# A change to a kernel

A Trainium2 kernel in raw Bass. Each change is traced through the code before it is run; then its result is given, and at the end why.

## The inputs

From the reference program:

~~~python
kernel_name = 'mk_xattn_seq_d2_seqx_r2_f3b50f'
~~~

The reference program's inputs, by name, type and shape:

~~~text
x: float32 [16, 512, 512]
ctx_1024: float32 [16, 77, 512]
mask_Bx1xSxS2_fk0: float32 [16, 1, 512, 77]
mask_1xS2_bf0: bool [1, 77]
L0_xattn_Wq: float32 [512, 512]
L0_xattn_bq: float32 [512]
L0_xattn_Wk: float32 [512, 512]
L0_xattn_bk: float32 [512]
L0_xattn_Wv: float32 [512, 512]
L0_xattn_bv: float32 [512]
L0_xattn_Wo: float32 [512, 512]
L0_xattn_bo: float32 [512]
L0_xattn_gamma: float32 [512]
L0_xattn_beta: float32 [512]
L1_xattn_m_norm_w: float32 [512]
L1_xattn_in_proj_w: float32 [512, 2320]
L1_xattn_conv_w: float32 [1280, 4]
L1_xattn_conv_b: float32 [1280]
L1_xattn_dt_bias: float32 [16]
L1_xattn_A_log: float32 [16]
L1_xattn_D_skip: float32 [16]
L1_xattn_gnorm_w: float32 [1024]
L1_xattn_out_proj_w: float32 [1024, 512]
L1_xattn_ca_ln_w: float32 [512]
L1_xattn_ca_ln_b: float32 [512]
L1_xattn_Wq: float32 [512, 512]
L1_xattn_Wk: float32 [512, 512]
L1_xattn_Wv: float32 [512, 512]
L1_xattn_Wo: float32 [512, 512]
~~~

## The kernel

This version passes the check below. Parts that the changes do not touch are left out, as marked.

~~~python
from contextlib import ExitStack
import concourse.bass as bass
from concourse import mybir
F32 = mybir.dt.float32
F32R = mybir.dt.float32r
U8 = mybir.dt.uint8
ALU = mybir.AluOpType
ACT = mybir.ActivationFunctionType
AX_X = mybir.AxisListType.X
P = 128
D = 512
KT = D // P
S = 512
TQ = S // P
C = 77
H0, HD0 = 16, 32
H1, HD1 = 8, 64
HPT = P // HD0
DI = 1024
MI = DI // P
HM = 16
NS = 128
CONVD = DI + 2 * NS
TAPS = 4
EPS = 1e-5
CLAMP = 50.0
MASKED = -1.0e9
KV_TILE = 112
DT_COLS = 64
ENGINES = ("tensor", "scalar", "vector", "gpsimd", "sync")
class Region:
    def __init__(self, nc, ctx, name, rows, lags, tables=None):
        self.tables = tables
        self.spare = ctx.enter_context(nc.sbuf_tensor(f"{name}_spare", [1, TQ], F32))
        self.nc, self.ctx, self.name, self.rows, self.lags = nc, ctx, name, rows, lags
        self.queue = {e: [] for e in ENGINES}
        self.count = {}
        self.step = {}
# ... lines 39 to 45 stand in the diff
            raised = dma or f"{stage}_{engine}"
            self.count[raised] = self.count.get(raised, 0) + 1
            self.step[raised] = 16 if dma else 1
            for n in [done] if isinstance(done, str) else (done or []):
                assert n not in self.named, n
                self.named[n] = (raised, self.count[raised])
                self.placed[n] = (stage, self.places)
            if dma:
                self.placed[dma] = (stage, self.places)
                self.named[dma] = (raised, self.count[raised])
        self.queue[engine].append((stage, build, list(after), raised, apart, first, self.places))
    def emit(self):
# ... lines 58 to 67 left out
        def turn(eng, q, t, stages):
            waited, base = {}, {}
            for stage, build, after, raised, apart, first, _ in q:
# ... lines 71 to 73 left out
                if first:
                    first(eng)
                for a in after:
# ... lines 77 to 79 left out
                        base[s] = t * per[s] if isinstance(t, int) else eng.snap(t * per[s])
                    ahead = (1 + shift - self.lags[stage]) * per[s] + k * self.step[s]
                    if waited.get(s, -10 ** 9) >= ahead:
# ... lines 83 to 89 stand in the diff
                    ins.then_inc(sem[raised], self.step[raised])
        def program(name):
            def body(eng):
# ... lines 93 to 108 left out
                if name == "sync":
                    for s in per:
                        if self.step[s] == 16:
                            eng.wait_ge(sem[s], (self.rows + 1) * per[s])
# ... lines 113 to 118 left out
def interleave(order, **steps):
    for c in order.replace(" ", ""):
        next(steps[c], None)
    for c, g in steps.items():
        rest = sum(1 for _ in g)
        assert rest == 0, (c, rest)
# ... lines 125 to 128 left out
def row(b, n=1):
    return slice(b, b + n) if isinstance(b, int) else bass.ds(b, n)
# ... lines 131 to 134 left out
def root_guess(r, stage, v, y, after, tag):
    r.put(stage, "scalar", lambda e, b: e.activation(y, v, ACT.Ln), after=after, done=f"{tag}_ln")
    r.put(stage, "scalar", lambda e, b: e.activation(y, y, ACT.Exp, scale=-0.5), after=[f"{tag}_ln"], done=f"{tag}_0")
def root_refine(r, stage, v, y, t, tag):
    steps = (lambda e, b: e.tensor_tensor(t, y, y, ALU.mult),
             lambda e, b: e.tensor_tensor(t, t, v, ALU.mult),
             lambda e, b: e.tensor_scalar(t, t, -0.5, 1.5, ALU.mult, ALU.add),
             lambda e, b: e.tensor_tensor(y, y, t, ALU.mult))
    for n, op in enumerate(steps):
        r.put(stage, "vector", op, after=[f"{tag}_{n}"], done=f"{tag}_{n + 1}" if n < 3 else tag)
def keys_values(nc, a, scratch):
    with ExitStack() as ctx:
        def sb(name, shape, dt=F32):
            return ctx.enter_context(nc.sbuf_tensor(f"kv_{name}", shape, dt))
        rows = a["ctxT"].shape[1] // KV_TILE
# ... lines 150 to 152 left out
        bk, bv = sb("bk", [P, KT]), sb("bv", [P, D])
# ... lines 154 to 159 left out
        ps = ctx.enter_context(nc.psum_tensor("kv_ps", [P, 8, 512], F32))
# ... lines 161 to 203 left out
def layer0(nc, a, scratch, rows):
    with ExitStack() as ctx:
        def sb(name, shape, dt=F32):
            return ctx.enter_context(nc.sbuf_tensor(f"l0_{name}", shape, dt))
        wq, wo = ([sb(f"{n}{h}", [P, KT, D], F32R) for h in "hl"] for n in ("wq", "wo"))
        bq, bo, gamma, beta = sb("bq", [P, KT]), sb("bo", [P, D]), sb("gamma", [P, D]), sb("beta", [P, D])
        ones = sb("ones", [C, HD0])
        x_in = sb("x_in", [P, KT, S])
        xs = [sb(f"x{h}", [P, KT, S], F32R) for h in "hl"]
        qs = [sb(f"q{h}", [P, KT, S], F32R) for h in "hl"]
        kp = [sb(f"k{h}", [P, H0, C], F32R) for h in "hl"]
        v = sb("v", [C, D])
# ... lines 216 to 225 stand in the diff
        var, rstd, tmp = sb("var", [P, TQ]), sb("rstd", [P, TQ]), sb("tmp", [P, TQ])
        ms, rms, rinv, tmp2 = sb("ms", [P, TQ]), sb("rms", [P, TQ]), sb("rinv", [P, TQ]), sb("tmp2", [P, TQ])
        ps = ctx.enter_context(nc.psum_tensor("l0_ps", [P, 8, 512], F32))
        with ExitStack() as c2:
            w = Region(nc, c2, "l0w", 1, {"W": 0})
            put = lambda *p, **k: w.put("W", *p, **k)
            split_weights(w, [("wq", a["Wq0"].rearrange("(k p) n -> p k n", p=P), x_in, wq, HD0 ** -0.5, None),
                              ("wo", a["Wo0"].rearrange("(k p) n -> p k n", p=P), y, wo, 1.0, None)])
            put("sync", lambda e, b: e.dma_start(bq[:], tiles(a["bq0"]), allow_slow_non_contiguous=True), dma="bq")
            put("scalar", lambda e, b: e.dma_start(bo[:], spread(a["bo0"])), dma="bo")
            put("scalar", lambda e, b: e.dma_start(gamma[:], spread(a["gamma0"])), dma="gamma")
            put("scalar", lambda e, b: e.dma_start(beta[:], spread(a["beta0"])), dma="beta")
            put("gpsimd", lambda e, b: e.memset(ones[:], 1.0), done="ones")
            put("gpsimd", lambda e, b: e.memset(kp[0][:].bitcast(F32), 0.0), done="kz0")
            put("gpsimd", lambda e, b: e.memset(kp[1][:].bitcast(F32), 0.0), done="kz1")
# ... lines 241 to 247 stand in the diff
                    after=[("xl3", -1)], dma="x_in")
                for k in range(KT):
                    put("scalar" if k % 2 else "vector",
                        (lambda e, b, k=k: e.activation(xs[0][:, k, :], x_in[:, k, :], ACT.Copy)) if k % 2 else
                        (lambda e, b, k=k: e.tensor_copy(xs[0][:, k, :], x_in[:, k, :])),
                        after=["x_in", ("q3", -1)], done=f"xh{k}")
# ... lines 254 to 261 stand in the diff
                        dst = kp[n][j * HD0:(j + 1) * HD0, :, :].bitcast(F32).rearrange("p (m j) t -> p m j t", j=HPT)[:, :, j, :]
# ... lines 263 to 268 stand in the diff
                    for k in range(KT):
                        put("tensor", lambda e, b, m=m, k=k: mm3(e, ps[:, m, :], [w_[:, k, m * P:(m + 1) * P] for w_ in wq],
                            [x_[:, k, :] for x_ in xs], k == 0, k == KT - 1),
                            after=[f"xl{k}", f"xh{k}", (f"mul{12 + m}", -1)], done=f"q{m}" if k == KT - 1 else None)
                    put("scalar", lambda e, b, m=m: e.activation(qs[0][:, m, :], ps[:, m, :], ACT.Identity, bias=bq[:, m:m + 1]),
                        after=[f"q{m}", (f"S{4 * m + 3}", -1)], done=f"qh{m}")
                    put("vector", lambda e, b, m=m: e.scalar_tensor_tensor(out=qs[1][:, m, :], in0=ps[:, m, :], scalar=bq[:, m:m + 1],
                        in1=qs[0][:, m, :].bitcast(F32), op0=ALU.add, op1=ALU.subtract), after=[f"qh{m}"], done=f"ql{m}")
                    yield
                for h in range(H0):
                    m = h // HPT
                    free = f"ql{h}" if h < 4 else f"mul{h - 4}"
                    keys = [f"kp{n}{j}" for n in range(2) for j in range(HPT)] if h == 0 else []
                    put("tensor", lambda e, b, h=h, m=m: mm3(e, ps[0:C, h % 4, :], [k_[:, h, :] for k_ in kp], [q_[:, m, :] for q_ in qs]),
                        after=[f"ql{m}", free] + keys, done=f"S{h}")
                    put("vector", lambda e, b, h=h: e.tensor_tensor(sc[:, h % 4, :], ps[0:C, h % 4, :], mf[:], ALU.mult),
                        after=[f"S{h}", "mf", f"exp{h - 4}" if h >= 4 else (f"exp{12 + h}", -1)], done=f"mul{h}")
                    put("vector", lambda e, b, h=h: e.tensor_scalar(sc[:, h % 4, :], sc[:, h % 4, :], CLAMP, -CLAMP, ALU.min, ALU.max),
                        after=[f"mul{h}"], done=f"clip{h}")
                    put("scalar", lambda e, b, h=h: e.activation(pt[:, h, :], sc[:, h % 4, :], ACT.Exp),
                        after=[f"clip{h}", (f"pv{m}", -1)], done=f"exp{h}")
# ... lines 290 to 352 stand in the diff
        n = src.shape[2]
        w.put("W", "sync", lambda e, b, src=src, raw=raw, n=n: e.dma_start(raw[:, :, 0:n] if raw.shape[2] != n else raw[:], src), dma=name)
        for k in range(src.shape[1]):
            w.put("W", "vector", lambda e, b, k=k, raw=raw, n=n, number=number, column=column: e.tensor_scalar(
                raw[:, k, 0:n], raw[:, k, 0:n], number, None if column is None else column[:, k:k + 1],
                ALU.mult, ALU.bypass if column is None else ALU.mult),
                after=[name] + ([] if column is None else ["columns"]), done=f"{name}_s{k}")
# ... lines 360 to 363 left out
def mamba(nc, a, scratch, rows):
    XC, BC, CC, DC = DI, 2 * DI, 2 * DI + NS, 2 * DI + 2 * NS
    NCONV = CONVD // P
    with ExitStack() as ctx:
        def sb(name, shape, dt=F32):
            return ctx.enter_context(nc.sbuf_tensor(f"mb_{name}", shape, dt))
        wi = [sb(f"wi{h}", [P, KT, DC + P], F32R) for h in "hl"]
# ... lines 371 to 378 stand in the diff
        d1 = sb("d1", [P, S])
        ps = ctx.enter_context(nc.psum_tensor("mb_ps", [P, 8, 512], F32))
        with ExitStack() as c2:
            raw = c2.enter_context(nc.sbuf_tensor("mb_raw", [P, KT, DC + HM], F32))
            nw, gw = c2.enter_context(nc.sbuf_tensor("mb_nw", [P, KT], F32)), c2.enter_context(nc.sbuf_tensor("mb_gw", [P, MI], F32))
            sel_f = c2.enter_context(nc.sbuf_tensor("mb_self", [P, HM], F32))
            w = Region(nc, c2, "mbw", 1, {"W": 0})
# ... lines 386 to 391 left out
            for k in range(KT):
                again = slice(DC + 32, DC + 32 + HM)
                put("scalar", lambda e, b, k=k: e.activation(wi[0][:, k, again], raw[:, k, DC:DC + HM], ACT.Copy), after=[f"wi_s{k}", "wz1"], done=f"dh{k}")
                put("vector", lambda e, b, k=k: e.tensor_tensor(wi[1][:, k, again], raw[:, k, DC:DC + HM], wi[0][:, k, again].bitcast(F32), ALU.subtract),
                    after=[f"dh{k}"], done=f"dl{k}")
            put("sync", lambda e, b: e.dma_start(wo[:], a["Wout"].rearrange("(k p) n -> p k n", p=P)), dma="wo")
            for k in range(MI):
# ... lines 399 to 405 stand in the diff
                put("scalar", lambda e, b, j=j: e.dma_start(skip[j * 64:(j + 1) * 64, :], a["skip"].rearrange("(m j) -> j m", j=2)[j:j + 1, :].broadcast_to([64, MI]),
                    allow_slow_non_contiguous=True), dma=f"skip{j}")
# ... lines 408 to 410 left out
            put("vector", lambda e, b: e.memset(ones[:], 1.0))
# ... lines 412 to 417 left out
            put("scalar", lambda e, b: e.activation(sel[:], sel_f[:], ACT.Copy), after=["sel0", "sel1"])
            put("scalar", lambda e, b: e.activation(selp[:].rearrange("p m (j d) -> p (m j) d", j=2), sel_f[:].unsqueeze(2).broadcast_to([P, HM, 64]), ACT.Copy),
                after=["sel0", "sel1"])
            for n, at in enumerate((0, 32)):
                put("scalar", lambda e, b, at=at: e.activation(am[at:at + HM, :], am[at:at + HM, :], ACT.Exp), after=[f"am{n}"], done=f"ae{n}")
                put("vector", lambda e, b, at=at: e.tensor_scalar(am[at:at + HM, :], am[at:at + HM, :], -1.0, None, ALU.mult), after=[f"ae{n}"])
            w.emit()
# ... lines 425 to 431 stand in the diff
        u, sq, ssq = sb("u", [P, MI, S]), sb("sq", [P, S]), sb("ssq", [P, S])
        bt, ct, bk, g = sb("bt", [P, S]), sb("ct", [P, S]), sb("bk", [P, TQ, P]), sb("g", [P, S])
        v, ex, ul = sb("v", [P, S]), sb("ex", [P, S]), sb("ul", [P, S])
        dec2, pre2 = sb("dec2", [P, S], F32R), sb("pre2", [P, S], F32R)
        dtT, dg, dl = sb("dtT", [P, TQ, HM]), sb("dg", [HM, TQ, HM]), sb("dl", [P, TQ, HM])
        o, so = sb("o", [P, 2, D]), sb("so", [P, TQ])
        starts, ends = slice(0, S, P), slice(P - 1, S, P)
        with ExitStack() as c2:
# ... lines 440 to 444 left out
            def convolve(put, tag, bank, j, ring, free):
# ... lines 446 to 448 left out
                for k in reversed(range(last)):
                    n = last - k
                    put("vector", lambda e, b, k=k, n=n: e.scalar_tensor_tensor(out=cv[:, ring, n:S], in0=ps[:, bank, 0:S - n], scalar=cw[:, j, k:k + 1],
                        in1=cv[:, ring, n:S], op0=ALU.mult, op1=ALU.add), after=[f"{tag}_t{k + 1}"], done=f"{tag}_t{k}")
            def prepare():
                put = lambda *p, **k: r.put("A", *p, **k)
                put("sync", lambda e, b: e.dma_start(ri[:], scratch["rinv"][row(b)].rearrange("b p q -> (b p) q")), after=[("ys3", -1)], dma="ri")
                for q in range(TQ):
                    put("sync", lambda e, b, q=q: e.dma_start(y[:, q % 2, :], scratch["y"][row(b), :, q, :].rearrange("b p d -> (b p) d")),
# ... lines 458 to 464 stand in the diff
                    src = ps[:, q % 2, :].rearrange("p (k t) -> p k t", k=KT)
                    put("scalar", lambda e, b, cols=cols, src=src: e.activation(yt[0][:, :, cols], src, ACT.Copy), after=[f"yt{q}", ("z7", -1)], done=f"yh{q}")
                    put("vector", lambda e, b, cols=cols, src=src: e.tensor_tensor(yt[1][:, :, cols], src, yt[0][:, :, cols].bitcast(F32), ALU.subtract),
                        after=[f"yh{q}"], done=f"yl{q}")
                    if q % 2:
                        yield
                project(put, "dt", 2, DC, ["yl3", ("xp7", -1), ("dl", -1)])
                put("vector", lambda e, b: e.tensor_scalar(v[:], ps[:, 2, :], dtb[:, 0:1], None, ALU.add), after=["dt", ("dlm", -1)], done="v")
                put("vector", lambda e, b: e.scalar_tensor_tensor(out=ex[:], in0=v[:], scalar=-1.0, in1=v[:], op0=ALU.mult, op1=ALU.min), after=["v", ("dec", -1), ("d1", -1)], done="na")
                put("scalar", lambda e, b: e.activation(ex[:], ex[:], ACT.Exp), after=["na"], done="e",
                    first=lambda e: e.preload_act_table_set("natural_log_exp_and_others"))
# ... lines 476 to 482 left out
                for n, (tag, col, dst) in enumerate((("C", CC, ct), ("B", BC, bt))):
# ... lines 484 to 487 left out
                    yield
                put("vector", lambda e, b: e.tensor_copy(d1[:, starts], ex[:, starts]), after=["dec"], done="d1")
                put("vector", lambda e, b: e.memset(ex[:, starts], 0.0), after=["d1"], done="dec0")
                put("vector", lambda e, b: e.tensor_copy(dec2[:], ex[:]), after=["dec0", ("L15", -1)], done="dech")
                put("vector", lambda e, b: e.tensor_tensor(dec2[32:64, :], ex[32:64, :], dec2[32:64, :].bitcast(F32), ALU.subtract), after=["dech"], done="dec2")
                put("vector", lambda e, b: e.tensor_tensor_scan(ul[:], ex[:], d1[:], 0.0, ALU.mult, ALU.add), after=["dec0"], done="pre")
                put("vector", lambda e, b: e.tensor_copy(pre2[:], ul[:]), after=["pre", ("Pb7", -1)], done="preh")
# ... lines 495 to 501 stand in the diff
                put("vector", lambda e, b: e.tensor_copy(dtT[:], ps[:, 2, 0:TQ * HM].rearrange("p (c h) -> p c h", c=TQ)), after=["dlm", ("xp7", -1)], done="dtT")
                put("vector", lambda e, b: e.tensor_copy(dl[:], ps[:, 2, TQ * HM:2 * TQ * HM].rearrange("p (c h) -> p c h", c=TQ)), after=["dlm", ("H7", -1)], done="dl")
                for c in range(TQ):
# ... lines 505 to 511 stand in the diff
                yield
# ... lines 513 to 556 stand in the diff
                            put("vector", lambda e, b, c=c, j=j, m=m, cols=cols: e.scalar_tensor_tensor(out=hs[:, c, cols], in0=hs[:, c - 1, cols],
# ... lines 558 to 586 stand in the diff
                    for k in range(MI):
                        put("tensor", lambda e, b, q=q, k=k: e.matmul(ps[:, 5 + q % 2, :], u[:, k, q * P:(q + 1) * P], wo[:, k, :], start=(k == 0), stop=(k == MI - 1)),
                            after=["u7", "w7", "t7", f"oc{q - 2}" if q >= 2 else "w7"], done=f"o{q}" if k == MI - 1 else None)
                    put("scalar", lambda e, b, q=q: e.activation(o[:, q % 2, :], ps[:, 5 + q % 2, :], ACT.Copy),
                        after=[f"o{q}", f"o_out{q - 2}" if q >= 2 else (f"o_out{q + 2}", -1)], done=f"oc{q}")
# ... lines 592 to 603 stand in the diff
        def sb(name, shape, dt=F32):
            return ctx.enter_context(nc.sbuf_tensor(f"l1_{name}", shape, dt))
        wq, wo = ([sb(f"{n}{h}", [P, KT, D], F32R) for h in "hl"] for n in ("wq", "wo"))
        qb = sb("qb", [P, KT])
        eye = sb("eye", [P, P])
        keep, neg = sb("keep", [P, C]), sb("neg", [P, C])
        o_in, y_in, ss = sb("o_in", [P, TQ, D]), sb("y_in", [P, TQ, D]), sb("ss", [P, TQ])
# ... lines 611 to 618 left out
        pt = sb("pt", [C, H1, S])
        cs = [sb(f"c{h}", [P, KT, S], F32R) for h in "hl"]
        ot = sb("ot", [P, TQ, D])
        vu, ru, t1 = sb("vu", [P, TQ]), sb("ru", [P, TQ]), sb("t1", [P, TQ])
        st, mv = sb("st", [P, TQ, 6]), sb("mv", [P, TQ, 2])
        var, rstd, t2 = sb("var", [P, TQ]), sb("rstd", [P, TQ]), sb("t2", [P, TQ])
        ps = ctx.enter_context(nc.psum_tensor("l1_ps", [P, 8, 512], F32))
# ... lines 626 to 648 left out
        with ExitStack() as c2:
            r = Region(nc, c2, "l1", rows, {"A": 0, "B": 1}, "natural_log_exp_and_others")
            def attend():
# ... lines 652 to 711 left out
                def normalise(q):
                    put("vector", lambda e, b: e.tensor_reduce(sm[:, q, :], sc[:, q, :, :], AX_X, ALU.add), after=[f"e{q}"], done=f"sm{q}")
                    put("vector", lambda e, b: e.reciprocal(rs[:, q, :], sm[:, q, :]), after=[f"sm{q}", (f"nm{q}", -1)], done=f"rs{q}")
                    put("gpsimd", lambda e, b: e.tensor_tensor(sc[:, q, :, :], sc[:, q, :, :], rs[:, q, :].unsqueeze(2).broadcast_to([P, H1, C]), ALU.mult),
                        after=[f"rs{q}"], done=f"nm{q}")
# ... lines 717 to 749 left out
def build(nc, a, out):
    rows = a["x"].shape[0]
# ... lines 752 to 754 left out
    scratch = {n: nc.dram_tensor(f"scratch_{n}", s, F32).ap() for n, s in shapes.items()}
# ... lines 756 to 759 left out
def kernel(**inputs):
# ... lines 761 to 764 left out
    l0, l1 = (lambda n: get(f"L0_xattn_{n}")), (lambda n: get(f"L1_xattn_{n}"))
# ... lines 766 to 784 left out
~~~

## The check

Each version is built for the chip and then run in the instruction-level simulator with its race detector on. The run must end, and the outputs must be finite and agree with the reference within bounds. A version can fail by a data race, a semaphore race, a deadlock, NaN or inf, wrong values, a read of memory that it has not written, or a refusal by the build. The simulator fills memory that was never written with NaN and refuses most reads of bytes that still belong to an earlier tile.

## Change 1, to the kernel above

~~~diff
--- before.py
+++ after.py
@@ -39,7 +39,7 @@
         self.named = {}
         self.placed = {}
         self.places = 0
-    def put(self, stage, engine, build, after=(), done=None, dma=None, apart=False, first=None):
+    def put(self, stage, engine, build, after=(), done=None, dma=None, apart=None, first=None):
         raised = None
         self.places += 1
         if done or dma:
@@ -83,7 +83,7 @@
                         continue
                     waited[s] = ahead
                     eng.wait_ge(sem[s], base[s] + ahead)
-                if apart is not False:
+                if apart is not None:
                     eng.memset(self.spare[:, apart:apart + 1], 0.0)
                 ins = build(eng, b)
                 if raised:
@@ -216,10 +216,11 @@
         m_in, mf = sb("m_in", [C, S]), sb("mf", [C, S])
         sc = sb("sc", [C, 4, S])
         pt = sb("pt", [C, H0, S])
-        lg, rd, nr = sb("lg", [P, S]), sb("rd", [P, S]), sb("nr", [P, S])
-        cn = sb("cn", [P, S])
+        lg, rd, nr = sb("lg", [P, 2, S]), sb("rd", [P, 2, S]), sb("nr", [P, 2, S])
+        cn = sb("cn", [P, 2, S])
         cs = [sb(f"c{h}", [P, KT, S], F32R) for h in "hl"]
         xb = sb("xb", [P, TQ, D])
+        res = sb("res", [P, TQ, D])
         y = sb("y", [P, TQ, D])
         sq = sb("sq", [P, D])
         st, mv = sb("st", [P, TQ, 6]), sb("mv", [P, TQ, 2])
@@ -241,7 +242,7 @@
             put("vector", lambda e, b: e.tensor_scalar(bq[:], bq[:], HD0 ** -0.5, None, ALU.mult), after=["bq"], done="bqs")
             w.emit()
         with ExitStack() as c2:
-            r = Region(nc, c2, "l0", rows, {"X": 0, "A": 1, "B": 2}, "natural_log_exp_and_others")
+            r = Region(nc, c2, "l0", rows, {"X": 0, "K": 0, "V": 1, "A": 1, "B": 2, "C": 3, "R": 4}, "natural_log_exp_and_others")
             def load_split():
                 put = lambda *p, **k: r.put("X", *p, **k)
                 put("sync", lambda e, b: e.dma_start(x_in[:], a["xT"].rearrange("b (k p) t -> b p k t", p=P)[row(b)].rearrange("b p k t -> (b p) k t")),
@@ -254,8 +255,8 @@
                     put("gpsimd", lambda e, b, k=k: e.tensor_tensor(xs[1][:, k, :], x_in[:, k, :], xs[0][:, k, :].bitcast(F32), ALU.subtract),
                         after=[f"xh{k}", ("q3", -1)], done=f"xl{k}")
                 yield
-            def scores():
-                put = lambda *p, **k: r.put("A", *p, **k)
+            def load_keys():
+                put = lambda *p, **k: r.put("K", *p, **k)
                 for n, s in enumerate(("k0h", "k0l")):
                     for j in range(HPT):
                         src = scratch[s].rearrange("m p t -> p m t")[j * HD0:(j + 1) * HD0]
@@ -263,6 +264,16 @@
                         put("sync", lambda e, b, src=src, dst=dst: e.dma_start(dst, src[:, :, row(b * C, C)]),
                             after=[(f"S{H0 - 1}", -1)], dma=f"kp{n}{j}")
                 put("sync", lambda e, b: e.dma_start(m_in[:], a["maskT"][row(b)].rearrange("b c t -> (b c) t")), after=[("mf", -1)], dma="m_in")
+                yield
+            def load_values():
+                put = lambda *p, **k: r.put("V", *p, **k)
+                put("sync", lambda e, b: e.dma_start(v[:], scratch["v0"][row(b * C, C), :]), after=[("pv3", -1)], dma="v")
+                yield
+                put("sync", lambda e, b: e.dma_start(xb[:], a["x"].rearrange("b (q p) d -> b p q d", p=P)[row(b)].rearrange("b p q d -> (b p) q d")),
+                    after=[("r3", -1)], dma="x_tok")
+                yield
+            def scores():
+                put = lambda *p, **k: r.put("A", *p, **k)
                 put("vector", lambda e, b: e.tensor_scalar(mf[:], m_in[:], 0.5, 0.5, ALU.mult, ALU.add),
                     after=["m_in", (f"mul{H0 - 1}", -1)], done="mf")
                 for m in range(KT):
@@ -290,63 +301,70 @@
                     yield
             def values_out():
                 put = lambda *p, **k: r.put("B", *p, **k)
-                put("sync", lambda e, b: e.dma_start(v[:], scratch["v0"][row(b * C, C), :]), after=[("pv3", -1)], dma="v")
-                put("sync", lambda e, b: e.dma_start(xb[:], a["x"].rearrange("b (q p) d -> b p q d", p=P)[row(b)].rearrange("b p q d -> (b p) q d")),
-                    after=[("r3", -1)], dma="x_tok")
-                for m in range(KT):
+                def banks(m):
+                    return 4 + 2 * (m % 2)
+                def weigh_values(m):
+                    free = [f"cn{m - 2}"] if m >= 2 else [("r2", -1), ("r3", -1), (f"cn{m + 2}", -1)]
                     for j in range(HPT):
                         h = HPT * m + j
-                        put("tensor", lambda e, b, j=j, h=h: e.matmul(ps[j * HD0:(j + 1) * HD0, 4, :], v[:, h * HD0:(h + 1) * HD0], pt[:, h, :], start=True, stop=True),
-                            after=["v", f"exp{h}", f"cn{m - 1}" if m else ("cn3", -1)])
+                        put("tensor", lambda e, b, j=j, h=h: e.matmul(ps[j * HD0:(j + 1) * HD0, banks(m), :], v[:, h * HD0:(h + 1) * HD0], pt[:, h, :], start=True, stop=True),
+                            after=["v", f"exp{h}"] + free)
                     for j in range(HPT):
                         h = HPT * m + j
-                        put("tensor", lambda e, b, j=j, h=h: e.matmul(ps[j * HD0:(j + 1) * HD0, 5, :], ones[:], pt[:, h, :], start=True, stop=True),
+                        put("tensor", lambda e, b, j=j, h=h: e.matmul(ps[j * HD0:(j + 1) * HD0, banks(m) + 1, :], ones[:], pt[:, h, :], start=True, stop=True),
                             done=f"pv{m}" if j == HPT - 1 else None)
-                    put("scalar", lambda e, b: e.activation(lg[:], ps[:, 5, :], ACT.Ln), after=[f"pv{m}"], done=f"lg{m}")
-                    put("scalar", lambda e, b: e.activation(rd[:], lg[:], ACT.Exp, scale=-1.0),
-                        after=[f"lg{m}", f"nr{m - 1}" if m else ("nr3", -1)], done=f"rd{m}")
-                    yield
-                    put("vector", lambda e, b: e.tensor_tensor(nr[:], ps[:, 5, :], rd[:], ALU.mult), after=[f"rd{m}"], done=f"sg{m}")
-                    put("vector", lambda e, b: e.scalar_tensor_tensor(out=nr[:], in0=nr[:], scalar=2.0, in1=rd[:], op0=ALU.subtract, op1=ALU.mult),
+                    put("scalar", lambda e, b: e.activation(lg[:, m % 2, :], ps[:, banks(m) + 1, :], ACT.Ln), after=[f"pv{m}"], done=f"lg{m}")
+                    put("scalar", lambda e, b: e.activation(rd[:, m % 2, :], lg[:, m % 2, :], ACT.Exp, scale=-1.0),
+                        after=[f"lg{m}", f"nr{m - 2}" if m >= 2 else (f"nr{m + 2}", -1)], done=f"rd{m}")
+                def divide(m):
+                    put("vector", lambda e, b: e.tensor_tensor(nr[:, m % 2, :], ps[:, banks(m) + 1, :], rd[:, m % 2, :], ALU.mult), after=[f"rd{m}", f"cn{m - 2}" if m >= 2 else (f"cn{m + 2}", -1)], done=f"sg{m}")
+                    put("vector", lambda e, b: e.scalar_tensor_tensor(out=nr[:, m % 2, :], in0=nr[:, m % 2, :], scalar=2.0, in1=rd[:, m % 2, :], op0=ALU.subtract, op1=ALU.mult),
                         after=[f"sg{m}"], done=f"nr{m}")
-                    put("vector", lambda e, b: e.scalar_tensor_tensor(out=cn[:], in0=ps[:, 4, :], scalar=-1.0, in1=nr[:], op0=ALU.mult, op1=ALU.mult),
-                        after=[f"nr{m}", f"cl{m - 1}" if m else ("cl3", -1)], done=f"cn{m}")
-                    put("scalar", lambda e, b, m=m: e.activation(cs[0][:, m, :], cn[:], ACT.Copy), after=[f"cn{m}", ("o3", -1)], done=f"ch{m}")
-                    put("gpsimd", lambda e, b, m=m: e.tensor_tensor(cs[1][:, m, :], cn[:], cs[0][:, m, :].bitcast(F32), ALU.subtract),
+                    put("vector", lambda e, b: e.scalar_tensor_tensor(out=cn[:, m % 2, :], in0=ps[:, banks(m), :], scalar=-1.0, in1=nr[:, m % 2, :], op0=ALU.mult, op1=ALU.mult),
+                        after=[f"nr{m}", f"cl{m - 2}" if m >= 2 else (f"cl{m + 2}", -1)], done=f"cn{m}")
+                    put("scalar", lambda e, b: e.activation(cs[0][:, m, :], cn[:, m % 2, :], ACT.Copy), after=[f"cn{m}", ("o3", -1)], done=f"ch{m}")
+                    put("gpsimd", lambda e, b: e.tensor_tensor(cs[1][:, m, :], cn[:, m % 2, :], cs[0][:, m, :].bitcast(F32), ALU.subtract),
                         after=[f"ch{m}"], done=f"cl{m}")
-                    put("gpsimd", lambda e, b, m=m: e.tensor_tensor(xb[:, m, :], xb[:, m, :], bo[:], ALU.add), after=["x_tok"], done=f"xb{m}")
+                    put("gpsimd", lambda e, b: e.tensor_tensor(xb[:, m, :], xb[:, m, :], bo[:], ALU.add), after=["x_tok"], done=f"xb{m}")
+                for step in ((weigh_values, 0), (weigh_values, 1), (divide, 0), (weigh_values, 2), (divide, 1), (weigh_values, 3), (divide, 2), (divide, 3)):
+                    step[0](step[1])
                     yield
                 for q in range(TQ):
                     for k in range(KT):
                         put("tensor", lambda e, b, q=q, k=k: mm3(e, ps[:, 6 + q % 2, :], [c_[:, k, q * P:(q + 1) * P] for c_ in cs],
                             [w_[:, k, :] for w_ in wo], k == 0, k == KT - 1),
-                            after=["cl3", f"r{q - 2}" if q >= 2 else (f"r{q + 2}", -1)], done=f"o{q}" if k == KT - 1 else None)
-                    put("vector", lambda e, b, q=q: e.tensor_tensor(y[:, q, :], ps[:, 6 + q % 2, :], xb[:, q, :], ALU.add),
-                        after=[f"o{q}", f"xb{q}", ("y_out", -1), (f"sq{q}", -1)], done=f"r{q}")
-                    put("vector", lambda e, b, q=q: e.bn_stats(st[:, q, :], y[:, q, :]), after=[f"r{q}"], done=f"st{q}")
+                            after=[f"ch{k}", f"cl{k}", f"r{q - 2}" if q >= 2 else "cn3"], done=f"o{q}" if k == KT - 1 else None)
+                    put("vector", lambda e, b, q=q: e.tensor_tensor(res[:, q, :], ps[:, 6 + q % 2, :], xb[:, q, :], ALU.add),
+                        after=[f"o{q}", f"xb{q}", (f"n{q}", -1)], done=f"r{q}")
+                    put("vector", lambda e, b, q=q: e.bn_stats(st[:, q, :], res[:, q, :]), after=[f"r{q}"], done=f"st{q}")
                     put("vector", lambda e, b, q=q: e.bn_aggr(mv[:, q, :], st[:, q, :]), after=[f"st{q}"], done=f"mv{q}", apart=q)
                     yield
                 put("vector", lambda e, b: e.tensor_scalar(var[:], mv[:, :, 1], EPS, None, ALU.add), after=["mv3"], done="var")
                 root_guess(r, "B", var[:], rstd[:], ["var"], "rstd")
                 yield
-                root_refine(r, "B", var[:], rstd[:], tmp[:], "rstd")
-                for q in range(TQ):
-                    put("vector", lambda e, b, q=q: e.tensor_scalar(y[:, q, :], y[:, q, :], mv[:, q, 0:1], rstd[:, q:q + 1], ALU.subtract, ALU.mult),
-                        after=["rstd"], done=f"n{q}")
+            def normalise():
+                put = lambda *p, **k: r.put("C", *p, **k)
+                root_refine(r, "C", var[:], rstd[:], tmp[:], "rstd")
+                for q in range(TQ):
+                    put("vector", lambda e, b, q=q: e.tensor_scalar(y[:, q, :], res[:, q, :], mv[:, q, 0:1], rstd[:, q:q + 1], ALU.subtract, ALU.mult),
+                        after=["rstd", ("y_out", -1), (f"sq{q}", -1)], done=f"n{q}")
                     put("gpsimd", lambda e, b, q=q: e.tensor_tensor(y[:, q, :], y[:, q, :], gamma[:], ALU.mult), after=[f"n{q}"], done=f"g{q}")
                     put("gpsimd", lambda e, b, q=q: e.tensor_tensor(y[:, q, :], y[:, q, :], beta[:], ALU.add), after=[f"g{q}"], done=f"y{q}")
-                yield
-                put("scalar", lambda e, b: e.dma_start(scratch["y"][row(b)].rearrange("b p q d -> (b p) q d"), y[:]), after=["y3"], dma="y_out")
+                put("sync", lambda e, b: e.dma_start(scratch["y"][row(b)].rearrange("b p q d -> (b p) q d"), y[:]), after=["y3"], dma="y_out")
+                yield
                 for q in range(TQ):
                     put("scalar", lambda e, b, q=q: e.activation(sq[:], y[:, q, :], ACT.Square, scale=D ** -0.5, accum_out=ms[:, q:q + 1]),
                         after=[f"y{q}", f"sq{q - 1}" if q else ("sq3", -1)] + ([("rms", -1)] if q == 0 else []), done=f"sq{q}")
-                put("vector", lambda e, b: e.tensor_scalar(rms[:], ms[:], EPS, None, ALU.add), after=["sq3"], done="rms")
-                root_guess(r, "B", rms[:], rinv[:], ["rms", ("rinv_out", -1)], "rinv")
-                yield
-                root_refine(r, "B", rms[:], rinv[:], tmp2[:], "rinv")
-                put("scalar", lambda e, b: e.dma_start(scratch["rinv"][row(b)].rearrange("b p q -> (b p) q"), rinv[:]), after=["rinv"], dma="rinv_out")
-                yield
-            interleave("B AB AB AB AB BBB X AA B AA B AA B AA B AAA B A B AA B A B A", A=scores(), B=values_out(), X=load_split())
+                yield
+                put("vector", lambda e, b: e.tensor_scalar(rms[:], ms[:], EPS, None, ALU.add), after=["sq3", ("rinv", -1)], done="rms")
+                root_guess(r, "C", rms[:], rinv[:], ["rms", ("rinv_out", -1)], "rinv")
+                yield
+            def store_rms():
+                root_refine(r, "R", rms[:], rinv[:], tmp2[:], "rinv")
+                r.put("R", "sync", lambda e, b: e.dma_start(scratch["rinv"][row(b)].rearrange("b p q -> (b p) q"), rinv[:]), after=["rinv"], dma="rinv_out")
+                yield
+            interleave("BC A BB A BB A BB A BX V AA B AA R B AAA C B AAA B V AA C AAAA B K",
+                       A=scores(), B=values_out(), C=normalise(), X=load_split(), K=load_keys(), V=load_values(), R=store_rms())
             r.emit()
 def split_weights(w, items):
     for name, src, raw, (hi, lo), number, column in items:
@@ -371,8 +389,9 @@
         wo = sb("wo", [P, MI, D])
         cw, cb, skip = sb("cw", [P, NCONV, TAPS]), sb("cb", [P, NCONV]), sb("skip", [P, MI])
         dtb, am = sb("dtb", [P, 1]), sb("am", [P, 1])
-        eye, eyes = sb("eye", [P, P]), sb("eyes", [P, TQ, P])
-        ones = sb("ones", [P, P])
+        eyes = sb("eyes", [P, TQ, P])
+        eye = eyes[:, 0, :]
+        ones = sb("ones", [P, 1])
         sel = sb("sel", [P, HM], F32R)
         selp = sb("selp", [P, MI, P], F32R)
         xp = sb("xp", [P, 2, TQ, 2 * P])
@@ -399,7 +418,6 @@
                 put("gpsimd", lambda e, b, k=k: e.tensor_tensor(wo[:, k, :], wo[:, k, :], gw[:, k:k + 1].broadcast_to([P, D]), ALU.mult), after=["wo", "gw"])
             put("sync", lambda e, b: e.dma_start(cw[:], a["cw"].rearrange("(j p) k -> p j k", p=P)), dma="cw")
             put("scalar", lambda e, b: e.dma_start(cb[:], tiles(a["cb"]), allow_slow_non_contiguous=True), dma="cb")
-            put("sync", lambda e, b: e.dma_start(eye[:], a["eye"]), dma="eye")
             for c in range(TQ):
                 put("sync", lambda e, b, c=c: e.dma_start(eyes[:, c, :], a["eye"]), dma=f"eyes{c}")
             for j in range(2):
@@ -425,7 +443,7 @@
         y = sb("y", [P, 2, D])
         ri = sb("ri", [P, TQ])
         yt = [sb(f"y{h}", [P, KT, S], F32R) for h in "hl"]
-        cv, xs, sz = sb("cv", [P, 2, S]), sb("xs", [P, 2, S]), sb("sz", [P, 2, S])
+        cv, xs, sz = sb("cv", [P, 2, S]), sb("xs", [P, 3, S]), sb("sz", [P, 3, S])
         lm, gm = sb("lm", [P, 2, S]), sb("gm", [P, 2, 2, S])
         xw = sb("xw", [P, 2, TQ - 1, P])
         pb, hs, yw = sb("pb", [P, S]), sb("hs", [P, TQ - 1, P]), sb("yw", [P, S])
@@ -458,7 +476,7 @@
                         after=[f"yt{q - 2}" if q >= 2 else (f"yt{q + 2}", -1)], dma=f"y{q}")
                     put("vector", lambda e, b, q=q: e.tensor_scalar(y[:, q % 2, :], y[:, q % 2, :], ri[:, q:q + 1], None, ALU.mult), after=["ri", f"y{q}"], done=f"ys{q}")
                     for k in range(KT):
-                        put("tensor", lambda e, b, q=q, k=k: e.transpose(ps[:, q % 2, k * P:(k + 1) * P], y[:, q % 2, k * P:(k + 1) * P], eye[:]),
+                        put("tensor", lambda e, b, q=q, k=k: e.transpose(ps[:, q % 2, k * P:(k + 1) * P], y[:, q % 2, k * P:(k + 1) * P], eye),
                             after=[f"ys{q}"] + ([f"yl{q - 2}"] if q >= 2 else [("sz7", -1), ("x7_t0", -1)]),
                             done=f"yt{q}" if k == KT - 1 else None)
                     cols = slice(q * P, (q + 1) * P)
@@ -495,7 +513,7 @@
                 put("vector", lambda e, b: e.tensor_tensor(pre2[32:64, :], ul[32:64, :], pre2[32:64, :].bitcast(F32), ALU.subtract), after=["preh"], done="pre2")
                 put("vector", lambda e, b: e.tensor_tensor(dg[:], eye[0:HM, 0:HM].unsqueeze(1).broadcast_to([HM, TQ, HM]),
                     ul[0:HM, ends].unsqueeze(2).broadcast_to([HM, TQ, HM]), ALU.mult), after=["pre", ("dlm", -1)], done="dg")
-                put("tensor", lambda e, b: e.matmul(ps[:, 2, TQ * HM:2 * TQ * HM], ones[0:HM, :], dg[:], start=True, stop=True), after=["v", "dtv", "dg"])
+                put("tensor", lambda e, b: e.matmul(ps[:, 2, TQ * HM:2 * TQ * HM], ones[0:HM, :].broadcast_to([HM, P]), dg[:], start=True, stop=True), after=["v", "dtv", "dg"])
                 for c in range(TQ):
                     put("tensor", lambda e, b, c=c: e.transpose(ps[:, 2, c * HM:(c + 1) * HM], v[0:HM, c * P:(c + 1) * P], eye[0:HM, 0:HM]),
                         done="dlm" if c == TQ - 1 else None)
@@ -505,7 +523,7 @@
                     put("tensor", lambda e, b, c=c: e.matmul(ps[:, 0, c * P:(c + 1) * P], bt[:, c * P:(c + 1) * P], ct[:, c * P:(c + 1) * P], start=True, stop=True),
                         after=["Cs", "Bs", "C_t0"], done="G" if c == TQ - 1 else None)
                 for c in range(TQ):
-                    put("tensor", lambda e, b, c=c: e.transpose(ps[:, 1, c * P:(c + 1) * P], bt[:, c * P:(c + 1) * P], eye[:]),
+                    put("tensor", lambda e, b, c=c: e.transpose(ps[:, 1, c * P:(c + 1) * P], bt[:, c * P:(c + 1) * P], eye),
                         after=["Bs", "B_t0"], done="bT" if c == TQ - 1 else None)
                 put("scalar", lambda e, b: e.activation(g[:], ps[:, 0, :], ACT.Copy), after=["G", ("gm15", -1)], done="g")
                 put("scalar", lambda e, b: e.activation(bk[:], ps[:, 1, :].rearrange("p (c n) -> p c n", c=TQ), ACT.Copy), after=["bT", ("St7", -1)], done="bk")
@@ -513,44 +531,48 @@
             def inner():
                 put = lambda *p, **k: r.put("P", *p, **k)
                 for m in range(MI):
-                    n = m % 2
+                    n, f = m % 2, m % 3
                     project(put, f"x{m}", 0, XC + m * P, ["yl3", f"x{m - 1}_t0" if m else "g"])
                     convolve(put, f"x{m}", 0, m, n, f"xs{m - 2}" if m >= 2 else "Cs" if m == 0 else "Bs")
-                    put("scalar", lambda e, b, n=n: e.activation(xs[:, n, :], cv[:, n, :], ACT.Silu),
-                        after=[f"x{m}_t0", f"w{m - 2}" if m >= 2 else (f"w{m + 6}", -1)], done=f"xs{m}")
+                    put("scalar", lambda e, b, n=n, f=f: e.activation(xs[:, f, :], cv[:, n, :], ACT.Silu),
+                        after=[f"x{m}_t0"] + [f"w{m - 3}" if m >= 3 else ("w7", -1)], done=f"xs{m}")
+                    yield
                     project(put, f"z{m}", 1, m * P, [f"sz{m - 1}" if m else "bk"])
-                    put("scalar", lambda e, b, n=n: e.activation(sz[:, n, :], ps[:, 1, :], ACT.Silu),
-                        after=[f"z{m}", f"u{m - 2}" if m >= 2 else (f"u{m + 6}", -1)], done=f"sz{m}")
+                    put("scalar", lambda e, b, f=f: e.activation(sz[:, f, :], ps[:, 1, :], ACT.Silu),
+                        after=[f"z{m}"] + [f"u{m - 3}" if m >= 3 else ("u7", -1)], done=f"sz{m}")
                     yield
             def scan():
                 put = lambda *p, **k: r.put("S", *p, **k)
-                for m in range(MI):
-                    n = m % 2
-                    prev = lambda tag, d=1: f"{tag}{m - d}" if m >= d else (f"{tag}{m - d + MI}", -1)
+                def prev(m, tag, d=1):
+                    return f"{tag}{m - d}" if m >= d else (f"{tag}{m - d + MI}", -1)
+                def weights(m):
+                    n, f = m % 2, m % 3
                     for j in range(2):
                         h = 2 * m + j
                         put("tensor", lambda e, b, j=j, h=h: e.matmul(ps[:, 3 + j, :], sel[:, h:h + 1].broadcast_to([P, P]), dec2[:], start=True, stop=True),
-                            after=["dec2", prev("pb") if j == 0 else (f"L{h - 2}" if h >= 2 else ("L15", -1))], done=f"De{h}")
+                            after=["dec2", f"pb{m - 2}" if m >= 2 else ("pb7", -1), f"L{h - 2}" if h >= 2 else (f"L{h + 14}", -1)], done=f"De{h}")
                         put("vector", lambda e, b, j=j: e.tensor_tensor_scan(lm[:, j, :], ps[:, 3 + j, :], eyes[:].rearrange("p c t -> p (c t)"), 0.0, ALU.mult, ALU.add),
-                            after=[f"De{h}", f"gm{h - 2}" if h >= 2 else (f"gm{h + 14}", -1), prev("xw")], done=f"L{h}")
+                            after=[f"De{h}", f"gm{h - 2}" if h >= 2 else (f"gm{h + 14}", -1), prev(m, "xw")], done=f"L{h}")
                     for c in range(TQ):
-                        put("tensor", lambda e, b, n=n, c=c: e.transpose(ps[:, 2, c * P:(c + 1) * P], xs[:, n, c * P:(c + 1) * P], eye[:]),
-                            after=[f"xs{m}", prev("xp"), "dl", "dtT"], done=f"tx{m}" if c == TQ - 1 else None)
+                        put("tensor", lambda e, b, c=c: e.transpose(ps[:, 2, c * P:(c + 1) * P], xs[:, f, c * P:(c + 1) * P], eye),
+                            after=[f"xs{m}", prev(m, "xp"), "dl", "dtT"], done=f"tx{m}" if c == TQ - 1 else None)
                     put("vector", lambda e, b, m=m, n=n: e.tensor_tensor(
                         xp[:, n, :, :].rearrange("p c (q d) -> p c q d", q=4)[:, :, 0::3, :],
                         ps[:, 2, :].rearrange("p (c j d) -> p c j d", c=TQ, j=2),
                         dtT[:, :, 2 * m:2 * m + 2].unsqueeze(3).broadcast_to([P, TQ, 2, 64]), ALU.mult),
-                        after=[f"tx{m}", prev("Yi", 2)], done=f"xp{m}")
+                        after=[f"tx{m}", prev(m, "Yi", 2)], done=f"xp{m}")
                     for j in range(2):
                         put("gpsimd", lambda e, b, j=j, n=n: e.tensor_tensor(xw[:, n, :, j * 64:(j + 1) * 64], xp[:, n, 0:TQ - 1, j * 192:j * 192 + 64],
                             lm[:, j, P - 1:(TQ - 1) * P:P].unsqueeze(2).broadcast_to([P, TQ - 1, 64]), ALU.mult),
-                            after=[f"xp{m}", f"L{2 * m + j}", prev("St", 2)], done=f"xw{m}" if j else f"xw{m}_0")
+                            after=[f"xp{m}", f"L{2 * m + j}", prev(m, "St", 2)], done=f"xw{m}" if j else f"xw{m}_0")
                         put("gpsimd", lambda e, b, j=j, n=n: e.tensor_tensor(gm[:, n, j, :], lm[:, j, :], g[:], ALU.mult),
-                            after=["g", prev("Yi", 2)], done=f"gm{2 * m + j}")
+                            after=["g", prev(m, "Yi", 2)], done=f"gm{2 * m + j}")
+                def outputs(m):
+                    n, f = m % 2, m % 3
                     for c in range(TQ - 1):
                         put("tensor", lambda e, b, n=n, c=c: e.matmul(ps[:, 7, c * P:(c + 1) * P], bk[:, c, :], xw[:, n, c, :], start=True, stop=True),
-                            after=["bk", f"xw{m}", prev("H")], done=f"St{m}" if c == TQ - 2 else None)
-                    put("vector", lambda e, b: e.tensor_copy(hs[:, 0, :], ps[:, 7, 0:P]), after=[f"St{m}", prev("Yo")], done=f"H{m}_1")
+                            after=["bk", f"xw{m}", prev(m, "H")], done=f"St{m}" if c == TQ - 2 else None)
+                    put("vector", lambda e, b: e.tensor_copy(hs[:, 0, :], ps[:, 7, 0:P]), after=[f"St{m}", prev(m, "Yo")], done=f"H{m}_1")
                     for c in range(1, TQ - 1):
                         for j in range(2):
                             cols = slice(j * 64, (j + 1) * 64)
@@ -558,29 +580,35 @@
                                 scalar=dl[:, c, 2 * m + j:2 * m + j + 1], in1=ps[:, 7, c * P + j * 64:c * P + (j + 1) * 64], op0=ALU.mult, op1=ALU.add),
                                 after=[f"H{m}_{c}", "dl"], done=None if j == 0 else f"H{m}_{c + 1}" if c < TQ - 2 else f"H{m}")
                     put("tensor", lambda e, b, m=m: e.matmul(ps[:, 3, :], selp[:, m, :], pre2[:], start=True, stop=True),
-                        after=["pre2", f"L{2 * m}"], done=f"Pb{m}")
-                    put("scalar", lambda e, b: e.activation(pb[:], ps[:, 3, :], ACT.Copy), after=[f"Pb{m}", prev("t")], done=f"pb{m}")
+                        after=["pre2", f"L{min(2 * m + 2, HM - 2)}"], done=f"Pb{m}")
+                    put("scalar", lambda e, b: e.activation(pb[:], ps[:, 3, :], ACT.Copy), after=[f"Pb{m}", prev(m, "t")], done=f"pb{m}")
                     for c in range(TQ):
                         for j in range(2):
                             put("tensor", lambda e, b, c=c, j=j, n=n: e.matmul(ps[:, 5, c * P:(c + 1) * P], xp[:, n, c, j * P:(j + 1) * P],
                                 gm[:, n, j, c * P:(c + 1) * P], start=(j == 0), stop=(j == 1)),
-                                after=[f"xp{m}", f"gm{2 * m + 1}", prev("w")], done=f"Yi{m}" if (c, j) == (TQ - 1, 1) else None)
+                                after=[f"xp{m}", f"gm{2 * m + 1}", prev(m, "w")], done=f"Yi{m}" if (c, j) == (TQ - 1, 1) else None)
                     for c in range(1, TQ):
                         put("tensor", lambda e, b, c=c: e.matmul(ps[:, 6, c * P:(c + 1) * P], hs[:, c - 1, :], ct[:, c * P:(c + 1) * P], start=True, stop=True),
-                            after=["Cs", f"H{m}", prev("t")], done=f"Yo{m}" if c == TQ - 1 else None)
+                            after=["Cs", f"H{m}", prev(m, "t")], done=f"Yo{m}" if c == TQ - 1 else None)
                     late = slice(P, S)
-                    put("vector", lambda e, b, n=n, m=m: e.scalar_tensor_tensor(out=yw[:, 0:P], in0=xs[:, n, 0:P], scalar=skip[:, m:m + 1],
-                        in1=ps[:, 5, 0:P], op0=ALU.mult, op1=ALU.add), after=[f"Yi{m}", f"xs{m}", prev("u")], done=f"w{m}_0")
+                    put("vector", lambda e, b: e.scalar_tensor_tensor(out=yw[:, 0:P], in0=xs[:, f, 0:P], scalar=skip[:, m:m + 1],
+                        in1=ps[:, 5, 0:P], op0=ALU.mult, op1=ALU.add), after=[f"Yi{m}", f"xs{m}", prev(m, "u")], done=f"w{m}_0")
                     put("vector", lambda e, b: e.tensor_tensor(yw[:, late], ps[:, 6, late], pb[:, late], ALU.mult), after=[f"Yo{m}", f"pb{m}"], done=f"t{m}")
                     put("vector", lambda e, b: e.tensor_tensor(yw[:, late], yw[:, late], ps[:, 5, late], ALU.add), after=[f"t{m}"], done=f"ty{m}")
-                    put("vector", lambda e, b, n=n, m=m: e.scalar_tensor_tensor(out=yw[:, late], in0=xs[:, n, late], scalar=skip[:, m:m + 1],
+                    put("vector", lambda e, b: e.scalar_tensor_tensor(out=yw[:, late], in0=xs[:, f, late], scalar=skip[:, m:m + 1],
                         in1=yw[:, late], op0=ALU.mult, op1=ALU.add), after=[f"ty{m}"], done=f"w{m}")
-                    put("gpsimd", lambda e, b, n=n, m=m: e.tensor_tensor(u[:, m, :], yw[:], sz[:, n, :], ALU.mult), after=[f"w{m}", f"sz{m}", ("o3", -1)], done=f"u{m}")
+                    put("gpsimd", lambda e, b: e.tensor_tensor(u[:, m, :], yw[:], sz[:, f, :], ALU.mult), after=[f"w{m}", f"sz{m}", ("o3", -1)], done=f"u{m}")
                     put("scalar", lambda e, b, m=m: e.activation(sq[:] if m else ssq[:], u[:, m, :], ACT.Square),
                         after=[f"u{m}", f"sa{m - 1}" if m > 1 else ("so_mm", -1)], done=f"sq{m}")
                     if m:
                         put("gpsimd", lambda e, b: e.tensor_tensor(ssq[:], ssq[:], sq[:], ALU.add), after=[f"sq{m}", f"sq{m - 1}" if m == 1 else f"sa{m - 1}"], done=f"sa{m}")
-                    yield
+                for m in range(MI + 1):
+                    if m < MI:
+                        weights(m)
+                        yield
+                    if m:
+                        outputs(m - 1)
+                        yield
             def out():
                 put = lambda *p, **k: r.put("O", *p, **k)
                 for q in range(TQ):
@@ -592,12 +620,12 @@
                     put("sync", lambda e, b, q=q: e.dma_start(scratch["o"][row(b), :, q, :].rearrange("b p d -> (b p) d"), o[:, q % 2, :]), after=[f"oc{q}"], dma=f"o_out{q}")
                     if q == 0:
                         for c in range(TQ):
-                            put("tensor", lambda e, b, c=c: e.matmul(ps[:, 7, c:c + 1], ssq[:, c * P:(c + 1) * P], ones[:, 0:1], start=True, stop=True),
+                            put("tensor", lambda e, b, c=c: e.matmul(ps[:, 7, c:c + 1], ssq[:, c * P:(c + 1) * P], ones[:], start=True, stop=True),
                                 after=["sa7", "H7"], done="so_mm" if c == TQ - 1 else None)
                         put("vector", lambda e, b: e.tensor_copy(so[:], ps[:, 7, 0:TQ]), after=["so_mm", ("so_out", -1)], done="so")
                         put("sync", lambda e, b: e.dma_start(scratch["ssq"][row(b)].rearrange("b p q -> (b p) q"), so[:]), after=["so"], dma="so_out")
                     yield
-            interleave("P PS PS PS PS PS PS PS S A O A A O A O A O A A", A=prepare(), P=inner(), S=scan(), O=out())
+            interleave("PPP" "S" "PPSS" "PPSS" "PPSS" "PPSS" "PPSS" "PPSS" "P" "SS" "A" "S" "A O A A O A O A O A", A=prepare(), P=inner(), S=scan(), O=out())
             r.emit()
 def layer1(nc, a, scratch, out, rows):
     with ExitStack() as ctx:
~~~

### Trace

1. Hunks, in order.
- `put`/emit: `apart` defaults to None, and the guard becomes `is not None`.
- layer0 buffers: `lg`, `rd`, `nr`, `cn` gain two slots, and `res` is new.
- layer0 region: stages K, V, C, R are added (lags 0, 1, 3, 4). DMAs move to K and V. PSUM banks 4-7 alternate by `banks(m)`. The norm goes to C and the rms refine to R, under a new order string.
- mamba buffers: `eye` becomes `eyes[:, 0, :]`, `ones` shrinks to [P, 1], `xs` and `sz` get three slots, and the `eye` load goes.
- mamba matmul: `ones[0:HM, :].broadcast_to([HM, P])` is the stationary operand.
- `inner`: one extra yield per m, ring f = m % 3.
- `scan`: split into `weights(m)` and `outputs(m)`, with new waits on bank 3.
- `out`: `ones[:]`. The mamba order string is also new.

2. `apart=q` with q = 0 formerly passed `is not False` and now passes `is not None`. The default now skips, as before. No behaviour changes.

3. layer0 order string against yields. A has 4 + 16 = 20 yields and the string gives 1+1+1+1+2+2+3+3+2+4 = 20. B has 8 + 4 + 1 = 13, and the string gives 13. C has 3, V 2, and X, K, R 1 each. All match.

4. Does a queue wait on something placed later in its own trip? K waits `S15` of the earlier row, which is the 20th A, and K stands last. The first V waits `pv3`, raised by the sixth B step (`weigh_values, 3`), and eight B steps precede it. The second V waits `r3`, the twelfth B, and stands after it. `r{q}` waits `n{q}` of the earlier row, from the first C, which precedes the ninth B. `rms` waits `rinv` of the earlier row, in R, ahead of the third C. No cycle appears.

5. layer0 banks. m = 0 writes 4 and 5 after `cn2` of the earlier row; m = 1 writes 6 and 7 after `r2`, `r3` and `cn3`; m = 2 waits `cn0`; m = 3 waits `cn1`. `o0` and `o1` use 6 and 7 after `cn3`, and `cn3` follows `sg3`, which follows the scalar reads of bank 7. `lg` slot 0 is rewritten for m = 2 after `pv2`, which follows `cn0`, hence `rd0`. Ordered.

6. `res` is rewritten at `r{q}` after `n{q}` of the row before, which also protects `mv`. `y` is rewritten after `y_out` and `sq{q}`. `rinv` is rewritten only after `rinv_out`. `xb` is reloaded after `r3`. These lines close the layer0 buffers.

7. Space. layer0 sums to about 192 KiB. Mamba in bytes: `wi` 77824, `wo` 16384, `cw/cb/skip` 232, `dtb/am` 8, `eyes` 2048, `ones` 4, `sel` 64, `selp` 4096, `xp` 8192, `d1` 2048: 110900. Then `y` 4096, `ri` 16, `yt` 16384, `cv` 4096, `xs` and `sz` 12288, `lm` 4096, `gm` 8192, `xw` 3072, `pb/hs/yw` 5632, `u/sq/ssq` 20480, `bt/ct/bk/g` 8192, `v/ex/ul` 6144, `dec2/pre2` 4096, `dtT/dg/dl` 768, `o/so` 4112: 101664. The total is 212564, plus 16 for the spare. The SBUF page of the Trainium skill gives about 208 KiB usable on trn2, 212992 bytes. Rounding each small tile to 32 bytes adds about 156. It fits narrowly, unless lines 440 to 444 allocate more.

8. New operands. `eyes0` writes the bytes that `eye` now names. The memset fills all of `ones`, and the stride-0 stationary read has the form of `sel[:, h:h+1].broadcast_to`. Legal on the printed lines.

9. Mamba order. P has 16 yields and the string 3 + 12 + 1. S has 16 and the string 1 + 12 + 2 + 1. A has 6 yields and the string 7, one to spare; O has 4, matching. After `PPP` (x0, z0, x1) and weights(0), round k holds z_k, x_{k+1}, weights(k), outputs(k-1). The tail is z7, weights(7), outputs(6), one A, outputs(7).

10. Rings of three. `xs{m}` waits `w{m-3}`; x3 in round 2 waits `w0` from round 1. `w{m-3}` also covers the transposes, through `Yi` and `xp`. `sz{m}` waits `u{m-3}`. The first three of a row wait `w7` or `u7` of the row before. Closed.

11. Bank 3 is shared by `De{2m}` (read by `L{2m}` on vector) and `Pb{m}` (read by `pb{m}` on scalar). Tensor order: De0, De2, Pb0, De4, Pb1, ..., De14, Pb6, Pb7. First trips: De2 waits `L0`, and Pb0 waits `L2`. Middle: De8 (m = 4) follows Pb2 and waits `pb2`, and Pb3 waits `L8`. Those close.

12. Last trip: Pb7 follows Pb6 with no De between them. Its wait is `f"L{min(2 * m + 2, HM - 2)}"`, which is `L14`, plus `pre2`. `L14` covers De14 but not the scalar read `activation(pb[:], ps[:, 3, :], ACT.Copy)` for m = 6. Does another tensor wait cover `pb6`? Yi6 waits `xp6`, `gm13`, `w5`; Yo6 waits `H6`, `t5`; St7 waits `xw7`, `H6`. On vector, `H6` stands before `t6`, the instruction that waits `pb6`. On gpsimd, `xw7` follows `sa5`, hence `sq5`, but `sq5` precedes `pb6` on scalar. The last `pb` wait of any De is `pb5`. None reaches `pb6`.

13. The A between outputs(6) and outputs(7) needs a look. Its transposes wait `ys0`, which stands on vector after `t6`, and `t6` waited `pb6`. So while a next row is being prepared, Pb7 is ordered by accident. `inner` waits `yl3` and `scan` waits `dec2` of their own row while P and S start ahead of A in the string, so A runs a row ahead of P and S. The final wait `(self.rows + 1) * per[s]` fits each stage running once per row. The last row's S therefore has no A beside it, and the cover is gone. The lag table itself is in lines left out.

14. In that last trip, tensor writes bank 3 for Pb7 while nothing orders it after scalar's read for `pb6`. The PSUM page states that a TensorE write with a ScalarE read on one bank and quadrant must be kept apart by a semaphore. Yi6, Yo6 and St7 probably delay Pb7 long enough in time, so the numbers may be right, but order is not established.

15. The other scan buffers: `lm` waits `gm{h-2}` and `xw`; `gm` and `xp` wait `Yi` two back; `xw` waits `St` two back; `hs` waits `Yo`. O waits nothing from A, and the printed A waits name P, S and A. No deadlock.

16. Forecast: the one fault found is Pb7 against the `pb6` read on bank 3 in the last row, unordered on the printed lines. The race detector should report it. The narrow mamba space is a lesser risk.

Verdict before the run: it fails with a data race (chance of passing: 14 in 100).

### Result

The version failed with a data race.

~~~text
PsumBankConflict: PSUM bank conflict (core 0): PE WRITE(mb_ps) and the earlier Activation READ(mb_ps) both use PSUM bank 3, partitions 0-31, and nothing orders them: the earlier instruction is Activation instruction #1653 and engine PE is only synchronized with Activation instructions through #1651.
Prior Instruction I-5875 : ACT Activation wait:S[mb_S_vector]>=1341 out=[dt.float32@mb_pb_set:[[512, 128], [1, 512]]] in=[dt.float32@mb_ps_set+1536:[[4096, 128], [1, 512]], 0, 1, 0] func=ActivationFunctionType.Copy  update:S[mb_S_scalar]++1
Current Instruction I-5376 :  PE Matmult out=[dt.float32@mb_ps_set+1536:[[4096, 128], [1, 512]]] in=[dt.float32r@mb_pre2_set:[[512, 128], [1, 512]], dt.float32r@mb_selp_set+896:[[1024, 128], [1, 128]]] start_tensor_calc=True stop_tensor_calc=True tile_size=(128, 128) tile_position=(0, 0)  update:S[mb_S_tensor]++1
~~~

## Trying a fix

Step 12 found this fault: the PE write is `Pb7` (`selp` offset 896 = 7 * 128), the Activation read #1653 is `pb6`, and PE is synchronized only through Activation #1651. `Pb{m}` itself must wait for the previous `pb`, which covers every row.

~~~diff
--- before.py
+++ after.py
@@ -581,5 +581,5 @@
                                 after=[f"H{m}_{c}", "dl"], done=None if j == 0 else f"H{m}_{c + 1}" if c < TQ - 2 else f"H{m}")
                     put("tensor", lambda e, b, m=m: e.matmul(ps[:, 3, :], selp[:, m, :], pre2[:], start=True, stop=True),
-                        after=["pre2", f"L{min(2 * m + 2, HM - 2)}"], done=f"Pb{m}")
+                        after=["pre2", f"L{min(2 * m + 2, HM - 2)}", prev(m, "pb")], done=f"Pb{m}")
                     put("scalar", lambda e, b: e.activation(pb[:], ps[:, 3, :], ACT.Copy), after=[f"Pb{m}", prev(m, "t")], done=f"pb{m}")
                     for c in range(TQ):
~~~

`Pb7` now waits for `pb6`, so bank 3 is read before it is rewritten, in the last row too. `pb{m-1}` stands earlier on scalar and waits only for `Pb{m-1}` and an earlier `t`, so no cycle arises; for m = 0 the wait repeats that of `De0`. No count or space changes. A fault later in the program, hidden by this stop, is the remaining risk. Chance of passing: 87 in 100.

The patched version passed the check.

The run confirms the cure: `prev(m, "pb")` closes the fault on `Pb7`, though the patched version was not run on a chip. No surplus order arises elsewhere, since `De{2m+2}` already waits `pb{m-1}` ahead of `Pb{m}` for m = 0 to 6, so that wait repeats there. It gives up only the freedom of `Pb7` to start before `pb6` has read; no line of the change is undone, and no other printed place needs mending.

## Why change 1 failed

The rule is from the PSUM page of the Trainium skill: a TensorE write and a ScalarE read of one bank and quadrant need a semaphore between them. In the passing kernel De14 waited pb6 through `prev("pb") if j == 0`, and Pb7 followed De14 on the in-order matmul queue. A chip is exposed too, to `PSUM_COLLISION` or wrong data; whether they overlap in time is not run.

The trace in hindsight. The forecast was right, and by the real cause. Step 12 decided it. The 212564 bytes recount correctly, and so do the counts of yields, except that one of the six for mamba's A is not in printed lines. Step 13's choice of the last row rested on the lag table in left-out lines. The vector stage S raises 80 counts per row and t5 is the 61st, so the message's 1341 fits a seventeenth block of 80; x has 16 rows, but the lag table is not printed and the last row stays likely. Step 7 left lines 440 to 444 open; the patched version, with the same buffers, passed and so settles the space. Its run also found no fault in the hunks that steps 2 to 11 and 15 closed, though none of them was tested alone.

To carry over. When a loop is skewed so that one stage's PSUM writes are protected by waits on the next trip's instructions, trace the last trip, where that instruction is absent. A clamped index such as `min(2 * m + 2, HM - 2)` may name an event that precedes the read to be covered.
